# Reordering the start-up value projection, its scaling, transposes and hi/lo split across the tensor, vector and scalar engines

A Trainium2 kernel in raw Bass, reviewed for correctness before it was run.

## The reference

~~~python
import numpy as np
import jax
import jax.numpy as jnp
def _softmax(x, axis=-1):
    return jax.nn.softmax(x, axis=axis)
def _gelu(x):
    return jax.nn.gelu(x, approximate=True)
def _silu(x):
    return jax.nn.silu(x)
def _sigmoid(x):
    return jax.nn.sigmoid(x)
def _layernorm(x, axis=-1, eps=1e-05):
    m = jnp.mean(x, axis=axis, keepdims=True)
    v = jnp.var(x, axis=axis, keepdims=True)
    return (x - m) / jnp.sqrt(v + eps)
def _scatter_add(tgt, idx, src, axis=0):
    return tgt.at[idx].add(src)
def _segment_sum(src, seg, n):
    return jax.ops.segment_sum(src, seg, n)
kernel_name = 'mk_xattn_seq_d1_seqx_r2_015b94'
def setup_inputs(seed: int=0):
    np.random.seed(seed)
    _w = jnp.asarray
    def _rec_inputs():
        import jax
        import jax.numpy as jnp
        _rk = jax.random.key(seed)
        x = -0.0001108 + 0.9999 * jax.random.normal(jax.random.fold_in(_rk, 1), (2, 2048, 640), jnp.float32)
        _lenS = 2048 - jax.random.randint(jax.random.fold_in(_rk, 7), (2,), 0, max(1, 2048 // 4) + 1, jnp.int32)
        _lenS2 = 77 - jax.random.randint(jax.random.fold_in(_rk, 8), (2,), 0, max(1, 77 // 4) + 1, jnp.int32)
        _ctx_2048P = jax.random.normal(jax.random.fold_in(_rk, 11), (2, 16, 1024), jnp.float32)
        _ctx_2048c = jax.random.dirichlet(jax.random.fold_in(_rk, 511), 0.3 * jnp.ones((16,), jnp.float32), (2, 77))
        _ctx_2048t = jnp.einsum('bsk,bkd->bsd', _ctx_2048c, _ctx_2048P)
        _ctx_2048t = _ctx_2048t * jax.lax.rsqrt(jnp.mean(jnp.square(_ctx_2048t)) + 1e-12) * 0.953939
        ctx_2048 = -0.000395056 + 1.00006 * (_ctx_2048t + 0.3 * jax.random.normal(jax.random.fold_in(_rk, 611), (2, 77, 1024), jnp.float32))
        return (x, ctx_2048)
    x, ctx_2048 = _rec_inputs()
    def _L0_xattn_setup():
        import jax, jax.numpy as jnp
        import numpy as np
        NUM_HEADS = 20
        TEXT_LEN = 77
        IP_SCALE = 1.0
        def _attend(q, k, v, sm_scale):
            scores = jnp.einsum('bhsd,bhld->bhsl', q, k) * sm_scale
            probs = jax.nn.softmax(scores, axis=-1)
            return jnp.einsum('bhsl,bhld->bhsd', probs, v)
        def _split_heads(x, h):
            b, s, c = x.shape
            return x.reshape(b, s, h, c // h).transpose(0, 2, 1, 3)
        def _merge_heads(x):
            b, h, s, d = x.shape
            return x.transpose(0, 2, 1, 3).reshape(b, s, h * d)
        key = jax.random.key(seed)
        ks = jax.random.split(key, 8)
        B, S, C, CC, L = (8, 2048, 640, 1024, TEXT_LEN + 4)
        sd_q = 1.0 / np.sqrt(C)
        sd_kv = 1.0 / np.sqrt(CC)
        return {'hidden_states': jax.random.normal(ks[0], (B, S, C), jnp.float32), 'encoder_hidden_states': jax.random.normal(ks[1], (B, L, CC), jnp.float32), 'Wq': jax.random.normal(ks[2], (C, C), jnp.float32) * sd_q, 'Wk': jax.random.normal(ks[3], (C, CC), jnp.float32) * sd_kv, 'Wv': jax.random.normal(ks[4], (C, CC), jnp.float32) * sd_kv, 'Wk_ip': jax.random.normal(ks[5], (C, CC), jnp.float32) * sd_kv, 'Wv_ip': jax.random.normal(ks[6], (C, CC), jnp.float32) * sd_kv, 'Wo': jax.random.normal(ks[7], (C, C), jnp.float32) * sd_q, 'bo': jnp.zeros((C,), jnp.float32)}
    _L0_xattn_all = _L0_xattn_setup()
    _L0_xattn_in = {k: v for k, v in _L0_xattn_all.items() if k in ('Wq', 'Wk', 'Wv', 'Wk_ip', 'Wv_ip', 'Wo', 'bo')}
    del _L0_xattn_all
    return {'x': x, 'ctx_2048': ctx_2048, 'L0_xattn_Wq': _L0_xattn_in['Wq'], 'L0_xattn_Wk': _L0_xattn_in['Wk'], 'L0_xattn_Wv': _L0_xattn_in['Wv'], 'L0_xattn_Wk_ip': _L0_xattn_in['Wk_ip'], 'L0_xattn_Wv_ip': _L0_xattn_in['Wv_ip'], 'L0_xattn_Wo': _L0_xattn_in['Wo'], 'L0_xattn_bo': _L0_xattn_in['bo']}
def reference(x, ctx_2048, L0_xattn_Wq, L0_xattn_Wk, L0_xattn_Wv, L0_xattn_Wk_ip, L0_xattn_Wv_ip, L0_xattn_Wo, L0_xattn_bo):
    import jax
    import jax.numpy as jnp
    def _L0_xattn_ref(hidden_states, encoder_hidden_states, Wq, Wk, Wv, Wk_ip, Wv_ip, Wo, bo):
        import jax, jax.numpy as jnp
        import numpy as np
        NUM_HEADS = 20
        TEXT_LEN = 77
        IP_SCALE = 1.0
        def _attend(q, k, v, sm_scale):
            scores = jnp.einsum('bhsd,bhld->bhsl', q, k) * sm_scale
            probs = jax.nn.softmax(scores, axis=-1)
            return jnp.einsum('bhsl,bhld->bhsd', probs, v)
        def _split_heads(x, h):
            b, s, c = x.shape
            return x.reshape(b, s, h, c // h).transpose(0, 2, 1, 3)
        def _merge_heads(x):
            b, h, s, d = x.shape
            return x.transpose(0, 2, 1, 3).reshape(b, s, h * d)
        residual = hidden_states
        B, S, C = hidden_states.shape
        H = NUM_HEADS
        D = C // H
        sm_scale = 1.0 / jnp.sqrt(jnp.asarray(D, hidden_states.dtype))
        text = encoder_hidden_states[:, :TEXT_LEN, :]
        ip = encoder_hidden_states[:, TEXT_LEN:, :]
        q = _split_heads(hidden_states @ Wq.T, H)
        k = _split_heads(text @ Wk.T, H)
        v = _split_heads(text @ Wv.T, H)
        out_text = _merge_heads(_attend(q, k, v, sm_scale))
        k_ip = _split_heads(ip @ Wk_ip.T, H)
        v_ip = _split_heads(ip @ Wv_ip.T, H)
        out_ip = _merge_heads(_attend(q, k_ip, v_ip, sm_scale))
        out = out_text + IP_SCALE * out_ip
        out = out @ Wo.T + bo
        return out + residual
    x = _L0_xattn_ref(x, ctx_2048, L0_xattn_Wq, L0_xattn_Wk, L0_xattn_Wv, L0_xattn_Wk_ip, L0_xattn_Wv_ip, L0_xattn_Wo, L0_xattn_bo)
    return x
_drawn_inputs = setup_inputs
def setup_inputs(seed=0):
    import zlib
    import numpy as np
    out = dict(_drawn_inputs(seed))
    spreads = {'L0_xattn_bo': (0.0, 0.1)}
    factors = {}
    for name, (base, spread) in spreads.items():
        noise = np.random.default_rng([zlib.crc32(name.encode()), seed]).standard_normal(out[name].shape)
        drawn = base * np.exp(spread * noise) if base else spread * noise
        out[name] = jnp.asarray(drawn.astype(out[name].dtype))
    for name, factor in factors.items():
        out[name] = (out[name] * factor).astype(out[name].dtype)
    return out
~~~

## The kernel before

This version passed the check below.

~~~python
import numpy as np
from contextlib import ExitStack
import concourse.bass as bass
from concourse import mybir
F32 = mybir.dt.float32
F32R = mybir.dt.float32r
F16 = mybir.dt.float16
ALU = mybir.AluOpType
ACT = mybir.ActivationFunctionType
AX_X = mybir.AxisListType.X
HEADS = 20
P = 128
TB = 512
def xattn_kernel(nc, x, ctx, wq, wk, wv, wo, bo, out):
    NB, _, G, _ = x.shape
    C = G * P
    HG = HEADS // G
    D = C // HEADS
    CC = ctx.shape[1]
    BL = ctx.shape[2]
    B = 2
    L = BL // B
    BPB = NB // B
    NU = NB * G
    TT = TB // P
    SCALE = float(D) ** -0.5
    TINY = 1e-30
    RS = 3
    KR = 3 * D + 1
    def exists(t):
        return not isinstance(t, int) or 0 <= t < NB
    def shift(t, g, n):
        return t + (g + n) // G, (g + n) % G
    def nth(t, g):
        return t * G + g
    def slot_uses(t, g):
        return t * len(range(g % RS, G, RS)) + g // RS + 1
    def slot_before(t, g):
        back = next(n for n in range(1, 2 * G) if (g - n) % G % RS == g % RS)
        return shift(t, g, -back)
    def out_tiles(t, g):
        if isinstance(t, int):
            if (t, g) == (NB - 1, G - 2):
                return [(NB - 2, G - 3), (NB - 2, G - 2)]
            if (t, g) == (NB - 1, G - 1):
                return [(NB - 2, G - 1)]
            if t >= NB or (t, g) < (1, 1):
                return []
        return [(t - 1, g - 1) if g >= 1 else (t - 2, G - 1)]
    def filling(t, g):
        return isinstance(t, int) and t * G + g <= G
    def value_group(t, g):
        return (nth(t, g) + 1,) if isinstance(t, int) and -1 <= nth(t, g) < G - 1 else ()
    def wo_chunks(t, g):
        return {0: (0, 1), G - 1: ()}.get(g, (g + 1,)) if isinstance(t, int) and t == 0 else ()
    def is_last(t):
        return isinstance(t, int) and t == NB - 1
    def x_split_at(t, g):
        return t + 1 if g == 3 and exists(t) and exists(t + 1) and not isinstance(t, int) or (
            g == 3 and isinstance(t, int) and 1 <= t < NB - 1) else None
    def attn_split_at(t, g):
        if isinstance(t, int) and (t, g) == (NB - 1, G - 1):
            return NB - 1, (0, 1, 2)
        if isinstance(t, int) and t == NB:
            return NB - 1, (3, 4) if g == 0 else ()
        return (t - 1, range(G)) if g == 0 and exists(t - 1) else (t, ())
    def run(engine, step, first, end):
        for g in (G - 2, G - 1):
            step(-1, g)
        for t in range(first):
            for g in range(G):
                step(t, g)
        for t in range(first, end):
            for g in range(G):
                step(t, g)
        for t in range(end, NB):
            for g in range(G):
                step(t, g)
        step(NB, 0)
    LOOP = (2, NB - 2)
    LOOP_PE = (BPB + 1, NB - 1)
    DVE_CHUNKS, POOL_CHUNKS = (1, 3), (0, 2, 4)
    DVE_HEADS, POOL_HEADS = (0,), (1, 2, 3)
    TOP_ACT, TOP_DVE = (0, 1, 2), (3,)
    with ExitStack() as stack:
        def sb(name, shape, dt, into=stack):
            return into.enter_context(nc.sbuf_tensor(name, shape, dt))
        def sem(name):
            return stack.enter_context(nc.semaphore(name))
        def sems(name, n):
            return [sem(f"{name}{i}") for i in range(n)]
        wq_hi = sb("wq_hi", [P, G, C], F32R)
        with ExitStack() as start_up:
            wq_sb = sb("wq_sb", [P, G, C], F32, start_up)
        wq_lo = sb("wq_lo", [P, G, C], F32R)
        wo_hi = sb("wo_hi", [P, G, C], F32R)
        with ExitStack() as start_up:
            wo_sb = sb("wo_sb", [P, G, C], F32, start_up)
        wo_lo = sb("wo_lo", [P, G, C], F32R)
        k_packed = sb("k_packed", [P, G, HG, BL], F32R)
        k_diag = sb("k_diag", [P, G, B, HG * L], F32R)
        v_hi = sb("v_hi", [L, B, C], F16)
        v_lo = sb("v_lo", [L, B, C], F16)
        v_scale = sb("v_scale", [P, G], F32)
        v_inv = sb("v_inv", [P, G], F32)
        bias = sb("bias", [P, G], F32)
        ident = sb("ident", [P, P], F32)
        ones = sb("ones", [L, D], F16)
        x_f = sb("x_f", [P, G, TB], F32)
        x_hi = sb("x_hi", [P, G, TB], F32R)
        x_lo = sb("x_lo", [P, G, TB], F32R)
        q_hi = sb("q_hi", [P, RS, TB], F32R)
        q_lo = sb("q_lo", [P, RS, TB], F32R)
        q_packed = sb("q_packed", [P, RS, HG, TB], F32R)
        mx = sb("mx", [P, RS, HG, TT], F32)
        mxT = sb("mxT", [HG * TT, RS, P], F32R)
        with ExitStack() as start_up:
            wk_sb = sb("wk_sb", [P, CC, C], F32, start_up)
            k_hi = sb("k_hi", [P, G, BL], F32R, start_up)
            k_lo = sb("k_lo", [P, G, BL], F32R, start_up)
        p_f = sb("p_f", [L, HG, TB], F32)
        p_hi = sb("p_hi", [L, HG, TB], F16)
        p_lo = sb("p_lo", [L, HG, TB], F16)
        rden = sb("rden", [P, TB], F32)
        attn = sb("attn", [P, G, TB], F32)
        with ExitStack() as start_up:
            wv_sb = sb("wv_sb", [P, CC, C], F32, start_up)
            ctx_sb = sb("ctx_sb", [P, CC, BL], F32, start_up)
            vT = sb("vT", [P, BL], F32, start_up)
        attn_hi = sb("attn_hi", [P, G, TB], F32R)
        attn_lo = sb("attn_lo", [P, G, TB], F32R)
        x_res = sb("x_res", [P, RS, TB], F32)
        out_sb = sb("out_sb", [P, RS, TB], F32)
        def bank(name):
            return stack.enter_context(nc.psum_tensor(name, [P, 512], F32))
        ps_q, ps_o, ps_pv, ps_den = bank("ps_q"), bank("ps_o"), bank("ps_pv"), bank("ps_den")
        ps_s = [bank("ps_s0"), bank("ps_s1")]
        ps_m = [bank("ps_m0"), bank("ps_m1")]
        ps_mT = ps_m[0][0:HG * TT, 512 - P:512]
        ps_k = [ps_s[0], ps_s[1], ps_pv, ps_den, ps_o]
        ps_v, ps_vt = ps_o[:, 0:BL], ps_o[0:L, 512 - B * P:512]
        ps_last = [ps_q, ps_m[0], ps_m[1], ps_o, ps_s[0]]
        def out_bank(t, k):
            if is_last(t):
                return ps_last[k]
            return ps_q if isinstance(t, int) and (t, k) == (NB - 2, G - 2) else ps_o
        ctx_in, bias_in = sem("ctx_in"), sem("bias_in")
        wq_in, wo_in, x_in = sems("wq_in", G), sems("wo_in", G), sems("x_in", G)
        wk_in, wv_in = sems("wk_in", CC), sems("wv_in", CC)
        kpack_in, ktop_done = sem("kpack_in"), sem("ktop_done")
        wq_hi_done, wq_lo_done = sem("wq_hi_done"), sem("wq_lo_done")
        wo_hi_done, wo_lo_done = sem("wo_hi_done"), sem("wo_lo_done")
        zero_done, const_done = sem("zero_done"), sem("const_done")
        kproj_done, khi_done, klo_done, diag_done = sem("kproj_done"), sem("khi_done"), sem("klo_done"), sem("diag_done")
        vproj_done, vscale_done, vT_done = sem("vproj_done"), sem("vscale_done"), sem("vT_done")
        vtr_done, vhi_done, vlo_done = sem("vtr_done"), sem("vhi_done"), sem("vlo_done")
        xhi_done, xlo_dve, xlo_pool = sem("xhi_done"), sem("xlo_dve"), sem("xlo_pool")
        q_chunks, qhi_done, qlo_done, qtop_act, qtop_dve = sem("q_chunks"), sem("qhi_done"), sem("qlo_done"), sem("qtop_act"), sem("qtop_dve")
        pack_in = sems("pack_in", RS)
        PACK = 16 * (2 * HG + 1)
        ms_done, max_done, mT_done, mT_copied = sem("ms_done"), sem("max_done"), sem("mT_done"), sem("mT_copied")
        s_done, pf_done, phi_done = sem("s_done"), sem("pf_done"), sem("phi_done")
        plo_dve, plo_pool = sem("plo_dve"), sem("plo_pool")
        pv_done, rden_done, norm_done = sem("pv_done"), sem("rden_done"), sem("norm_done")
        ahi_done, alo_dve, alo_pool = sem("ahi_done"), sem("alo_dve"), sem("alo_pool")
        o_chunks, outs_done = sem("o_chunks"), sem("outs_done")
        res_in, out_in = sems("res_in", RS), sems("out_in", RS)
        last_done, last_in = sem("last_done"), sem("last_in")
        block = stack.enter_context(nc.Block())
        @block.sync
        def _(sp):
            def load_x(t, chunks):
                for c in chunks:
                    if exists(t - 1):
                        sp.wait_ge(q_chunks, G * nth(t - 1, 0) + c + 1)
                    sp.dma_start(x_f[:, c, :], x[t, :, c, :]).then_inc(x_in[c], 16)
            sp.dma_start(ctx_sb[:, :, :], ctx).then_inc(ctx_in, 16)
            sp.dma_start(bias[:, :], bo).then_inc(bias_in, 16)
            for c in range(CC):
                sp.dma_start(wk_sb[:, c, :], wk[:, c, :]).then_inc(wk_in[c], 16)
            load_x(0, range(G))
            for c in range(G):
                sp.dma_start(wq_sb[:, c, :], wq[:, c, :]).then_inc(wq_in[c], 16)
            for c in range(CC):
                sp.dma_start(wv_sb[:, c, :], wv[:, c, :]).then_inc(wv_in[c], 16)
            for row, src, done in ((D, k_hi, khi_done), (2 * D, k_lo, klo_done)):
                sp.wait_ge(done, G)
                for i in range(HG):
                    sp.dma_start(k_packed[row:row + D, :, i, :].bitcast(F32),
                                 src[D * i:D * (i + 1), :, :].bitcast(F32)).then_inc(kpack_in, 16)
            def load_max(t, g):
                sp.wait_ge(mT_copied, nth(t, g) + 1)
                sp.dma_start(q_packed[3 * D:KR, g % RS, :, :].bitcast(F32).rearrange("o i (a c) -> o (i a) c", c=P),
                             mxT[:, g % RS, :].bitcast(F32)).then_inc(pack_in[g % RS], 16)
            def pack_q(t, g):
                for row, src, done in ((2 * D, q_hi, qhi_done), (D, q_lo, qlo_done)):
                    sp.wait_ge(done, nth(t, g) + 1)
                    for i in range(HG):
                        sp.dma_start(q_packed[row:row + D, g % RS, i, :].bitcast(F32),
                                     src[D * i:D * (i + 1), g % RS, :].bitcast(F32)).then_inc(pack_in[g % RS], 16)
            def step(t, g):
                if exists(shift(t, g, 1)[0]):
                    load_max(*shift(t, g, 1))
                xt = t + 2 if g == G - 1 else t + 1
                if exists(xt) and not (isinstance(xt, int) and xt == 0):
                    early = isinstance(xt, int) and xt == 1
                    load_x(xt, ({G - 1: (0, 1), 0: (2, 3), 1: (4,)} if early else
                                {G - 1: (0,), 0: (1,), 1: (2,), 2: (3, 4)}).get(g, ()))
                for c in wo_chunks(t, g):
                    sp.dma_start(wo_sb[:, c, :], wo[:, c, :]).then_inc(wo_in[c], 16)
                if exists(shift(t, g, 2)[0]):
                    pack_q(*shift(t, g, 2))
            run(sp, step, *LOOP)
        @block.gpsimd
        def _(pool):
            nc.gpsimd.memset(k_diag[:, :, :, :].bitcast(F32), 0.0).then_inc(const_done, 1)
            pool.wait_ge(const_done, 1)
            nc.gpsimd.memset(k_packed[3 * D:KR, :, :, :].bitcast(F32), -1.0).then_inc(const_done, 1)
            pool.wait_ge(const_done, 2)
            nc.gpsimd.memset(ones[:, :], 1.0).then_inc(const_done, 1)
            pool.wait_ge(const_done, 3)
            nc.gpsimd.memset(ident[:, :], 0.0).then_inc(zero_done, 1)
            pool.wait_ge(zero_done, 1)
            nc.gpsimd.affine_select(out=ident[:, :], in_=ident[:, :], compare_op=ALU.not_equal, fill=1.0,
                                    base=0, pattern=[[-1, P]], channel_multiplier=1).then_inc(const_done, 1)
            def x_low(t, chunks):
                for c in chunks:
                    pool.wait_ge(xhi_done, G * t + c + 1)
                    nc.gpsimd.tensor_tensor(x_lo[:, c, :], x_f[:, c, :], x_hi[:, c, :].bitcast(F32),
                                            ALU.subtract).then_inc(xlo_pool, 1)
            def p_low(t, g, i):
                pool.wait_ge(phi_done, HG * nth(t, g) + i + 1)
                pool.wait_ge(pf_done, HG * nth(t, g) + i + 1)
                if exists(shift(t, g, -1)[0]):
                    pool.wait_ge(pv_done, nth(t, g))
                nc.gpsimd.tensor_tensor(p_lo[:, i, :], p_f[:, i, :], p_hi[:, i, :],
                                        ALU.subtract).then_inc(plo_pool, 1)
            def attn_low(t, chunks):
                for c in chunks:
                    pool.wait_ge(ahi_done, G * t + c + 1)
                    nc.gpsimd.tensor_tensor(attn_lo[:, c, :], attn[:, c, :], attn_hi[:, c, :].bitcast(F32),
                                            ALU.subtract).then_inc(alo_pool, 1)
            x_low(0, POOL_CHUNKS)
            for i in range(HG):
                pool.wait_ge(khi_done, G)
                if i >= 1:
                    pool.wait_ge(ktop_done, i)
                nc.gpsimd.tensor_copy(k_packed[0:D, :, i, :],
                                      k_hi[D * i:D * (i + 1), :, :].bitcast(F32)).then_inc(ktop_done, 1)
            def wo_low(c):
                pool.wait_ge(wo_hi_done, c + 1)
                nc.gpsimd.tensor_tensor(wo_lo[:, c, :], wo_sb[:, c, :], wo_hi[:, c, :].bitcast(F32),
                                        ALU.subtract).then_inc(wo_lo_done, 1)
            def step(t, g):
                xt, (at, chunks) = x_split_at(t, g), attn_split_at(t, g)
                mine = [c for c in POOL_CHUNKS if c in chunks]
                if xt is not None:
                    x_low(xt, POOL_CHUNKS[:2])
                if exists(t):
                    p_low(t, g, 1)
                if xt is not None:
                    x_low(xt, POOL_CHUNKS[2:])
                attn_low(at, mine[:1])
                if exists(t):
                    p_low(t, g, 2)
                    p_low(t, g, 3)
                attn_low(at, mine[1:])
                if isinstance(t, int) and (t, g) == (0, 2):
                    x_low(1, POOL_CHUNKS)
                for c in wo_chunks(*shift(t, g, -1)):
                    wo_low(c)
            run(pool, step, *LOOP)
        @block.scalar
        def _(act):
            def x_high(t, chunks):
                for c in chunks:
                    act.wait_ge(x_in[c], 16 * (t + 1))
                    if exists(t - 1):
                        act.wait_ge(q_chunks, G * nth(t - 1, G - 1) + c + 1)
                    nc.scalar.copy(x_hi[:, c, :], x_f[:, c, :]).then_inc(xhi_done, 1)
            def start_k():
                for g in range(G):
                    act.wait_ge(kproj_done, g + 1)
                    nc.scalar.copy(k_hi[:, g, :], ps_k[g][:, 0:BL]).then_inc(khi_done, 1)
            def diagonal_k(b, heads):
                act.wait_ge(const_done, 1)
                act.wait_ge(khi_done, G)
                for i in heads:
                    rows = slice(D * i, D * (i + 1))
                    nc.scalar.copy(k_diag[rows, :, b, L * i:L * (i + 1)],
                                   k_hi[rows, :, L * b:L * (b + 1)].bitcast(F32)).then_inc(diag_done, 1)
            def w_high(w_in, w_sb, w_hi, done, chunks):
                for c in chunks:
                    act.wait_ge(w_in[c], 16)
                    nc.scalar.copy(w_hi[:, c, :], w_sb[:, c, :]).then_inc(done, 1)
            def v_high(g):
                act.wait_ge(vtr_done, B * (g + 1))
                nc.scalar.copy(v_hi[:, :, P * g:P * (g + 1)],
                               ps_vt.rearrange("l (b c) -> l b c", b=B)).then_inc(vhi_done, 1)
            def q_high(t, g):
                act.wait_ge(q_chunks, G * (nth(t, g) + 1))
                if exists(slot_before(t, g)[0]):
                    act.wait_ge(s_done, HG * (nth(*slot_before(t, g)) + 1))
                nc.scalar.copy(q_hi[:, g % RS, :], ps_q[:, :]).then_inc(qhi_done, 1)
            def q_top(t, g):
                act.wait_ge(qhi_done, nth(t, g) + 1)
                for i in TOP_ACT:
                    nc.scalar.copy(q_packed[0:D, g % RS, i, :],
                                   q_hi[D * i:D * (i + 1), g % RS, :].bitcast(F32)).then_inc(qtop_act, 1)
            def attn_high(t, chunks):
                for c in chunks:
                    act.wait_ge(norm_done, G * t + c + 1)
                    if exists(t - 1):
                        act.wait_ge(o_chunks, G * nth(t - 1, G - 1) + c + 1)
                    nc.scalar.copy(attn_hi[:, c, :], attn[:, c, :]).then_inc(ahi_done, 1)
            def exponentials(t, g, i):
                act.wait_ge(s_done, HG * nth(t, g) + i + 1)
                if exists(shift(t, g, -1)[0]):
                    if i in DVE_HEADS:
                        act.wait_ge(plo_dve, len(DVE_HEADS) * (nth(t, g) - 1) + DVE_HEADS.index(i) + 1)
                    else:
                        act.wait_ge(plo_pool, len(POOL_HEADS) * (nth(t, g) - 1) + POOL_HEADS.index(i) + 1)
                nc.scalar.activation(p_f[:, i, :], ps_s[i % 2][0:L, :], ACT.Exp,
                                     scale=SCALE).then_inc(pf_done, 1)
                if exists(shift(t, g, -1)[0]):
                    act.wait_ge(pv_done, nth(t, g))
                nc.scalar.activation(p_hi[:, i, :], ps_s[i % 2][0:L, :], ACT.Exp,
                                     scale=SCALE).then_inc(phi_done, 1)
            def copy_max(t, g):
                act.wait_ge(mT_done, nth(t, g) + 1)
                if exists(slot_before(t, g)[0]):
                    act.wait_ge(s_done, HG * (nth(*slot_before(t, g)) + 1))
                nc.scalar.copy(mxT[:, g % RS, :], ps_mT).then_inc(mT_copied, 1)
            def load_residual(t, k):
                if is_last(t):
                    return
                if exists(slot_before(t, k)[0]):
                    act.wait_ge(outs_done, nth(*slot_before(t, k)) + 1)
                act.dma_start(x_res[:, k % RS, :], x[t, :, k, :]).then_inc(res_in[k % RS], 16)
            def store(t, k):
                act.wait_ge(outs_done, nth(t, k) + 1)
                if is_last(t):
                    act.dma_start(out[t, k], x_f[:, k, :]).then_inc(last_in, 16)
                    return
                act.dma_start(out[t, k], out_sb[:, k % RS, :]).then_inc(out_in[k % RS], 16)
            x_high(0, range(G))
            w_high(wq_in, wq_sb, wq_hi, wq_hi_done, (0, 1, 2))
            start_k()
            w_high(wq_in, wq_sb, wq_hi, wq_hi_done, (3, 4))
            diagonal_k(0, range(HG))
            def step(t, g):
                xt, (at, chunks) = x_split_at(t, g), attn_split_at(t, g)
                if xt is not None:
                    x_high(xt, range(0, 3))
                if exists(t):
                    exponentials(t, g, 0)
                    exponentials(t, g, 1)
                for tile in out_tiles(*shift(t, g, -1)):
                    store(*tile)
                if xt is not None:
                    x_high(xt, range(3, G))
                attn_high(at, [c for c in (0, 1) if c in chunks])
                if exists(t):
                    exponentials(t, g, 2)
                if exists(shift(t, g, 1)[0]):
                    copy_max(*shift(t, g, 1))
                if exists(t):
                    exponentials(t, g, 3)
                for v in value_group(t, g):
                    v_high(v)
                attn_high(at, [c for c in (2, 3) if c in chunks])
                if exists(shift(t, g, 1)[0]):
                    q_top(*shift(t, g, 1))
                for tile in out_tiles(*shift(t, g, 1)):
                    load_residual(*tile)
                attn_high(at, [c for c in (4,) if c in chunks])
                if exists(shift(t, g, 2)[0]):
                    q_high(*shift(t, g, 2))
                if isinstance(t, int) and (t, g) == (0, 2):
                    x_high(1, range(G))
                if isinstance(t, int) and (t, g) == (-1, G - 2):
                    diagonal_k(1, range(HG))
                w_high(wo_in, wo_sb, wo_hi, wo_hi_done, wo_chunks(*shift(t, g, -1)))
            run(act, step, *LOOP)
            for k in range(G):
                store(NB - 1, k)
            for i in range(RS):
                act.wait_ge(out_in[i], 16 * (NB - 1) * len(range(i, G, RS)))
            act.wait_ge(last_in, 16 * G)
        @block.vector
        def _(dve):
            def start_k():
                for g in range(G):
                    dve.wait_ge(khi_done, g + 1)
                    nc.vector.tensor_tensor(k_lo[:, g, :], ps_k[g][:, 0:BL], k_hi[:, g, :].bitcast(F32),
                                            ALU.subtract).then_inc(klo_done, 1)
            def wq_low(chunks):
                for c in chunks:
                    dve.wait_ge(wq_hi_done, c + 1)
                    nc.vector.tensor_tensor(wq_lo[:, c, :], wq_sb[:, c, :],
                                            wq_hi[:, c, :].bitcast(F32), ALU.subtract).then_inc(wq_lo_done, 1)
            def scale_v(g):
                dve.wait_ge(vproj_done, g + 1)
                nc.vector.tensor_reduce(v_scale[:, g:g + 1], ps_v, AX_X, ALU.max,
                                        apply_absolute_value=True).then_inc(vscale_done, 1)
                dve.wait_ge(vscale_done, 3 * g + 1)
                nc.vector.tensor_scalar(v_scale[:, g:g + 1], v_scale[:, g:g + 1], TINY, None,
                                        ALU.max).then_inc(vscale_done, 1)
                dve.wait_ge(vscale_done, 3 * g + 2)
                nc.vector.reciprocal(v_inv[:, g:g + 1], v_scale[:, g:g + 1]).then_inc(vscale_done, 1)
                dve.wait_ge(vscale_done, 3 * g + 3)
                nc.vector.tensor_scalar(vT[:, :], ps_v, v_inv[:, g:g + 1], None, ALU.mult).then_inc(vT_done, 1)
            def v_low(g):
                dve.wait_ge(vhi_done, g + 1)
                nc.vector.tensor_tensor(v_lo[:, :, P * g:P * (g + 1)], ps_vt.rearrange("l (b c) -> l b c", b=B),
                                        v_hi[:, :, P * g:P * (g + 1)], ALU.subtract).then_inc(vlo_done, 1)
            def x_low(t, chunks):
                for c in chunks:
                    dve.wait_ge(xhi_done, G * t + c + 1)
                    nc.vector.tensor_tensor(x_lo[:, c, :], x_f[:, c, :], x_hi[:, c, :].bitcast(F32),
                                            ALU.subtract).then_inc(xlo_dve, 1)
            def q_low(t, g):
                dve.wait_ge(qhi_done, nth(t, g) + 1)
                nc.vector.tensor_tensor(q_lo[:, g % RS, :], ps_q[:, :], q_hi[:, g % RS, :].bitcast(F32),
                                        ALU.subtract).then_inc(qlo_done, 1)
            def q_top(t, g):
                dve.wait_ge(qhi_done, nth(t, g) + 1)
                for i in TOP_DVE:
                    nc.vector.tensor_copy(q_packed[0:D, g % RS, i, :],
                                          q_hi[D * i:D * (i + 1), g % RS, :].bitcast(F32)).then_inc(qtop_dve, 1)
            def reduce_max(t, g, tt):
                dve.wait_ge(ms_done, TT * nth(t, g) + tt + 1)
                if exists(slot_before(t, g)[0]):
                    dve.wait_ge(mT_done, nth(*slot_before(t, g)) + 1)
                nc.vector.tensor_reduce(mx[:, g % RS, :, tt],
                                        ps_m[tt % 2][:, 0:HG * L].rearrange("p (h k) -> p h k", k=L),
                                        AX_X, ALU.max).then_inc(max_done, 1)
            def p_low(t, g, i):
                dve.wait_ge(phi_done, HG * nth(t, g) + i + 1)
                dve.wait_ge(pf_done, HG * nth(t, g) + i + 1)
                nc.vector.tensor_tensor(p_lo[:, i, :], p_f[:, i, :], p_hi[:, i, :],
                                        ALU.subtract).then_inc(plo_dve, 1)
            def invert_den(t, g, half):
                cols = slice(TB // 2 * half, TB // 2 * (half + 1))
                dve.wait_ge(pv_done, nth(t, g) + 1)
                nc.vector.reciprocal(rden[:, cols], ps_den[:, cols]).then_inc(rden_done, 1)
            def normalise(t, g):
                dve.wait_ge(rden_done, 2 * (nth(t, g) + 1))
                if exists(t - 1):
                    if g in DVE_CHUNKS:
                        dve.wait_ge(alo_dve, len(DVE_CHUNKS) * (t - 1) + DVE_CHUNKS.index(g) + 1)
                    else:
                        dve.wait_ge(alo_pool, len(POOL_CHUNKS) * (t - 1) + POOL_CHUNKS.index(g) + 1)
                nc.vector.scalar_tensor_tensor(attn[:, g, :], ps_pv[:, :], v_scale[:, g:g + 1], rden[:, :],
                                               ALU.mult, ALU.mult).then_inc(norm_done, 1)
            def attn_low(t, c):
                dve.wait_ge(ahi_done, G * t + c + 1)
                nc.vector.tensor_tensor(attn_lo[:, c, :], attn[:, c, :], attn_hi[:, c, :].bitcast(F32),
                                        ALU.subtract).then_inc(alo_dve, 1)
            def finish_out(t, k):
                if is_last(t):
                    dve.wait_ge(last_done, k + 1)
                    nc.vector.scalar_tensor_tensor(x_f[:, k, :], out_bank(t, k)[:, :], bias[:, k:k + 1],
                                                   x_f[:, k, :], ALU.add, ALU.add).then_inc(outs_done, 1)
                    return
                dve.wait_ge(o_chunks, G * (nth(t, k) + 1))
                dve.wait_ge(res_in[k % RS], 16 * slot_uses(t, k))
                if exists(slot_before(t, k)[0]):
                    dve.wait_ge(out_in[k % RS], 16 * slot_uses(*slot_before(t, k)))
                nc.vector.scalar_tensor_tensor(out_sb[:, k % RS, :], out_bank(t, k)[:, :], bias[:, k:k + 1],
                                               x_res[:, k % RS, :], ALU.add, ALU.add).then_inc(outs_done, 1)
            x_low(0, DVE_CHUNKS)
            wq_low(range(G))
            start_k()
            dve.wait_ge(bias_in, 16)
            def step(t, g):
                xt, (at, chunks) = x_split_at(t, g), attn_split_at(t, g)
                last_t, last_g = shift(t, g, -1)
                if isinstance(t, int) and t == NB:
                    attn_low(at, 3)
                if xt is not None:
                    x_low(xt, DVE_CHUNKS[:1])
                if exists(shift(t, g, 1)[0]):
                    reduce_max(*shift(t, g, 1), 0)
                    reduce_max(*shift(t, g, 1), 1)
                if exists(t):
                    p_low(t, g, 0)
                if exists(shift(t, g, 1)[0]):
                    reduce_max(*shift(t, g, 1), 2)
                    reduce_max(*shift(t, g, 1), 3)
                if xt is not None:
                    x_low(xt, DVE_CHUNKS[1:])
                if exists(last_t):
                    invert_den(last_t, last_g, 0)
                for v in value_group(t, g):
                    scale_v(v)
                if exists(last_t):
                    invert_den(last_t, last_g, 1)
                for v in value_group(t, g):
                    v_low(v)
                if exists(last_t):
                    normalise(last_t, last_g)
                if exists(shift(t, g, 1)[0]):
                    q_top(*shift(t, g, 1))
                for tile in out_tiles(t, g):
                    finish_out(*tile)
                if 1 in chunks:
                    attn_low(at, 1)
                if exists(shift(t, g, 2)[0]):
                    q_low(*shift(t, g, 2))
                if 1 in chunks and 3 in chunks:
                    attn_low(at, 3)
                if isinstance(t, int) and (t, g) == (0, 2):
                    x_low(1, DVE_CHUNKS)
            run(dve, step, *LOOP)
            for k in range(G):
                finish_out(NB - 1, k)
        @block.tensor
        def _(pe):
            def start_k():
                pe.wait_ge(ctx_in, 16)
                for c in range(CC):
                    pe.wait_ge(wk_in[c], 16)
                    for g in range(G):
                        last = nc.tensor.matmul(ps_k[g][:, 0:BL], wk_sb[:, c, P * g:P * (g + 1)], ctx_sb[:, c, :],
                                                start=(c == 0), stop=(c == CC - 1))
                        if c == CC - 1:
                            last.then_inc(kproj_done, 1)
            def project_v(g):
                if g == 0:
                    pe.wait_ge(klo_done, G)
                else:
                    pe.wait_ge(vT_done, g)
                for c in range(CC):
                    pe.wait_ge(wv_in[c], 16)
                    last = nc.tensor.matmul(ps_v, wv_sb[:, c, P * g:P * (g + 1)], ctx_sb[:, c, :],
                                            start=(c == 0), stop=(c == CC - 1))
                last.then_inc(vproj_done, 1)
            def transpose_v(g):
                pe.wait_ge(const_done, 4)
                pe.wait_ge(vT_done, g + 1)
                if g >= 1:
                    pe.wait_ge(vlo_done, g)
                for b in range(B):
                    nc.tensor.transpose(ps_vt[:, P * b:P * (b + 1)], vT[:, L * b:L * (b + 1)],
                                        ident[:, :]).then_inc(vtr_done, 1)
            def project(ps, w_hi, w_lo, a_hi, a_lo, k, chunks, ready, done):
                for c in chunks:
                    ready(c)
                    for n, (w, a) in enumerate(((w_hi, a_hi), (w_lo, a_hi), (w_hi, a_lo))):
                        last = nc.tensor.matmul(ps[:, :], w[:, c, P * k:P * (k + 1)], a[:, c, :],
                                                start=(c == 0 and n == 0), stop=(c == G - 1 and n == 2))
                    last.then_inc(done, 1)
            def wait_chunk(hi, lo_dve, lo_pool, t, c):
                pe.wait_ge(hi, G * t + c + 1)
                if c in DVE_CHUNKS:
                    pe.wait_ge(lo_dve, len(DVE_CHUNKS) * t + DVE_CHUNKS.index(c) + 1)
                else:
                    pe.wait_ge(lo_pool, len(POOL_CHUNKS) * t + POOL_CHUNKS.index(c) + 1)
            def project_q(t, g, chunks):
                def ready(c):
                    if isinstance(t, int) and (t, g) == (0, 0):
                        pe.wait_ge(wq_hi_done, c + 1)
                        pe.wait_ge(wq_lo_done, c + 1)
                    if g == 0:
                        wait_chunk(xhi_done, xlo_dve, xlo_pool, t, c)
                if chunks[0] == 0 and exists(shift(t, g, -1)[0]):
                    pe.wait_ge(qlo_done, nth(t, g))
                project(ps_q, wq_hi, wq_lo, x_hi, x_lo, g, chunks, ready, q_chunks)
            def max_scores(t, g, tt, b):
                if tt == 0:
                    pe.wait_ge(qhi_done, nth(t, g) + 1)
                if tt >= 2:
                    pe.wait_ge(max_done, TT * nth(t, g) + tt - 1)
                elif exists(shift(t, g, -1)[0]):
                    pe.wait_ge(max_done, TT * (nth(t, g) - 1) + tt + 3)
                    pe.wait_ge(mT_copied, nth(t, g))
                nc.tensor.matmul(ps_m[tt % 2][:, 0:HG * L], q_hi[:, g % RS, P * tt:P * (tt + 1)],
                                 k_diag[:, g, b, :], start=True, stop=True).then_inc(ms_done, 1)
            def transpose_max(t, g):
                pe.wait_ge(max_done, TT * (nth(t, g) + 1))
                nc.tensor.transpose(ps_mT, mx[:, g % RS, :, :].rearrange("p i t -> p (i t)"),
                                    ident[:, :]).then_inc(mT_done, 1)
            def scores(t, g, i, b):
                if i == 0:
                    pe.wait_ge(pack_in[g % RS], PACK * slot_uses(t, g))
                    pe.wait_ge(qtop_act, len(TOP_ACT) * (nth(t, g) + 1))
                    pe.wait_ge(qtop_dve, len(TOP_DVE) * (nth(t, g) + 1))
                if i >= 2 or exists(shift(t, g, -1)[0]):
                    pe.wait_ge(phi_done, HG * nth(t, g) + i - 1)
                nc.tensor.matmul(ps_s[i % 2][0:L, :], k_packed[0:KR, g, i, L * b:L * (b + 1)],
                                 q_packed[0:KR, g % RS, i, :], start=True, stop=True).then_inc(s_done, 1)
            def values(t, g, b):
                def attend(v, p, **flags):
                    for i in range(HG):
                        nc.tensor.matmul(ps_pv[D * i:D * (i + 1), :], v[:, b, P * g + D * i:P * g + D * (i + 1)],
                                         p[:, i, :], tile_position=(0, D * i), **flags)
                def add_up(p, **flags):
                    for i in range(HG):
                        last = nc.tensor.matmul(ps_den[D * i:D * (i + 1), :], ones[:, :], p[:, i, :],
                                                tile_position=(0, D * i), **flags)
                    return last
                pe.wait_ge(phi_done, HG * (nth(t, g) + 1))
                if exists(shift(t, g, -1)[0]):
                    pe.wait_ge(norm_done, nth(t, g))
                attend(v_hi, p_hi, start=True, stop=False)
                attend(v_lo, p_hi, start=False, stop=False)
                add_up(p_hi, start=True, stop=False)
                pe.wait_ge(plo_dve, len(DVE_HEADS) * (nth(t, g) + 1))
                pe.wait_ge(plo_pool, len(POOL_HEADS) * (nth(t, g) + 1))
                attend(v_hi, p_lo, start=False, stop=True)
                add_up(p_lo, start=False, stop=True).then_inc(pv_done, 1)
            def project_out(t, k, chunks):
                def ready(c):
                    if k == 0:
                        wait_chunk(ahi_done, alo_dve, alo_pool, t, c)
                if chunks[0] == 0 and out_bank(t, k) is ps_q:
                    pe.wait_ge(qlo_done, NU)
                elif chunks[0] == 0 and exists(shift(t, k, -1)[0]):
                    pe.wait_ge(outs_done, nth(t, k))
                project(out_bank(t, k), wo_hi, wo_lo, attn_hi, attn_lo, k, chunks, ready, o_chunks)
            def last_tiles(c):
                wait_chunk(ahi_done, alo_dve, alo_pool, NB - 1, c)
                for k in range(G):
                    if c == 0 and k == 0:
                        pe.wait_ge(outs_done, nth(NB - 2, G - 1))
                    if c == 0 and k == 1:
                        pe.wait_ge(max_done, TT * NU)
                        pe.wait_ge(mT_copied, NU)
                    if c == 0 and k == 3:
                        pe.wait_ge(outs_done, nth(NB - 1, 0))
                    if c == 0 and k == 4:
                        pe.wait_ge(phi_done, HG * NU)
                    for n, (w, a) in enumerate(((wo_hi, attn_hi), (wo_lo, attn_hi), (wo_hi, attn_lo))):
                        last = nc.tensor.matmul(ps_last[k][:, :], w[:, c, P * k:P * (k + 1)], a[:, c, :],
                                                start=(c == 0 and n == 0), stop=(c == G - 1 and n == 2))
                    if c == G - 1:
                        last.then_inc(last_done, 1)
            start_k()
            def batch(t):
                return t // BPB if isinstance(t, int) else B - 1
            def step(t, g):
                max_t, max_g = shift(t, g, 1)
                last_t, last_g = shift(t, g, -1)
                tiles = out_tiles(t, g)
                fill = filling(t, g) and (t, g) != (-1, G - 2)
                if isinstance(t, int) and t == -1 and g == G - 1:
                    pe.wait_ge(diag_done, HG)
                    pe.wait_ge(klo_done, G)
                if isinstance(t, int) and (t, g) == (0, 0):
                    pe.wait_ge(kpack_in, 16 * 2 * HG)
                    pe.wait_ge(ktop_done, HG)
                if isinstance(t, int) and (t, g) == (1, 1):
                    pe.wait_ge(wo_hi_done, G)
                    pe.wait_ge(wo_lo_done, G)
                    pe.wait_ge(diag_done, HG * B)
                if exists(max_t) and fill:
                    max_scores(max_t, max_g, 0, batch(max_t))
                    max_scores(max_t, max_g, 1, batch(max_t))
                if exists(last_t) and not fill:
                    values(last_t, last_g, batch(last_t))
                if exists(t):
                    scores(t, g, 0, batch(t))
                    scores(t, g, 1, batch(t))
                if exists(last_t) and fill:
                    pe.wait_ge(vlo_done, nth(t, g))
                    values(last_t, last_g, batch(last_t))
                if exists(max_t) and not fill:
                    max_scores(max_t, max_g, 0, batch(max_t))
                    max_scores(max_t, max_g, 1, batch(max_t))
                if fill:
                    project_q(*shift(t, g, 2), (0,))
                if tiles:
                    project_out(*tiles[0], (0, 1))
                if exists(max_t):
                    max_scores(max_t, max_g, 2, batch(max_t))
                    max_scores(max_t, max_g, 3, batch(max_t))
                if exists(t):
                    scores(t, g, 2, batch(t))
                if fill:
                    for v in value_group(t, g):
                        project_v(v)
                    transpose_max(max_t, max_g)
                if tiles:
                    project_out(*tiles[0], (2, 3))
                if exists(t):
                    scores(t, g, 3, batch(t))
                if fill:
                    project_q(*shift(t, g, 2), (1,))
                    for v in value_group(t, g):
                        transpose_v(v)
                    project_q(*shift(t, g, 2), (2, 3, 4))
                elif exists(max_t):
                    transpose_max(max_t, max_g)
                if tiles:
                    project_out(*tiles[0], (4,))
                if exists(shift(t, g, 2)[0]) and not fill:
                    project_q(*shift(t, g, 2), range(G))
                for tile in tiles[1:]:
                    project_out(*tile, range(G))
                if isinstance(t, int) and (t, g) == (NB - 1, G - 1):
                    last_tiles(0)
                if isinstance(t, int) and t == NB:
                    for c in range(1, G):
                        last_tiles(c)
            run(pe, step, *LOOP_PE)
def kernel(x, ctx_2048, L0_xattn_Wq, L0_xattn_Wk, L0_xattn_Wv, L0_xattn_Wk_ip, L0_xattn_Wv_ip, L0_xattn_Wo,
           L0_xattn_bo):
    import concourse.bacc as bacc
    from concourse.bass_utils import run_bass_kernel_spmd
    Bn, S, C = x.shape
    _, L, CC = ctx_2048.shape
    G = C // P
    NB = Bn * S // TB
    def w_layout(w):
        w = np.asarray(w)
        return np.ascontiguousarray(w.reshape(w.shape[0], -1, P).transpose(2, 1, 0))
    arrays = {
        "x": np.ascontiguousarray(np.asarray(x).reshape(NB, TB, G, P).transpose(0, 3, 2, 1)),
        "ctx": w_layout(np.asarray(ctx_2048).reshape(Bn * L, CC)),
        "wq": w_layout(L0_xattn_Wq),
        "wk": w_layout(L0_xattn_Wk),
        "wv": w_layout(L0_xattn_Wv),
        "wo": w_layout(L0_xattn_Wo),
        "bo": np.ascontiguousarray(np.asarray(L0_xattn_bo).reshape(G, P).T),
    }
    nc = bacc.Bacc("TRN2", target_bir_lowering=False, num_devices=1)
    aps = [nc.dram_tensor(f"in_{n}", a.shape, mybir.dt.from_np(a.dtype), kind="ExternalInput").ap()
           for n, a in arrays.items()]
    out = nc.dram_tensor("out", (NB, G, P, TB), F32, kind="ExternalOutput").ap()
    xattn_kernel(nc, *aps, out)
    r = run_bass_kernel_spmd(nc, [{f"in_{n}": a for n, a in arrays.items()}], core_ids=[0])
    got = r.results[0]["out"]
    return got.transpose(0, 3, 1, 2).reshape(Bn, S, C)
~~~

## The change

While the pipeline fills, the five value groups are projected, scaled, transposed and split into fp16 high and low parts in between the attention work. The change issues `project_v` and `scale_v` at the top of each step and `transpose_v` in the middle. `v_high` and `v_low` move earlier to match. The scaled value tile should then be ready when the tensor engine wants to transpose it, and the query projection can run as one unbroken run over chunks 1 to 4.

~~~diff
--- before.py
+++ after.py
@@ -361,14 +361,14 @@
                     x_high(xt, range(3, G))
                 attn_high(at, [c for c in (0, 1) if c in chunks])
                 if exists(t):
                     exponentials(t, g, 2)
+                for v in value_group(t, g):
+                    v_high(v)
                 if exists(shift(t, g, 1)[0]):
                     copy_max(*shift(t, g, 1))
                 if exists(t):
                     exponentials(t, g, 3)
-                for v in value_group(t, g):
-                    v_high(v)
                 attn_high(at, [c for c in (2, 3) if c in chunks])
                 if exists(shift(t, g, 1)[0]):
                     q_top(*shift(t, g, 1))
                 for tile in out_tiles(*shift(t, g, 1)):
@@ -479,8 +479,10 @@
                 if isinstance(t, int) and t == NB:
                     attn_low(at, 3)
                 if xt is not None:
                     x_low(xt, DVE_CHUNKS[:1])
+                for v in value_group(t, g):
+                    scale_v(v)
                 if exists(shift(t, g, 1)[0]):
                     reduce_max(*shift(t, g, 1), 0)
                     reduce_max(*shift(t, g, 1), 1)
                 if exists(t):
@@ -492,14 +494,11 @@
                     x_low(xt, DVE_CHUNKS[1:])
                 if exists(last_t):
                     invert_den(last_t, last_g, 0)
                 for v in value_group(t, g):
-                    scale_v(v)
+                    v_low(v)
                 if exists(last_t):
                     invert_den(last_t, last_g, 1)
-                for v in value_group(t, g):
-                    v_low(v)
-                if exists(last_t):
                     normalise(last_t, last_g)
                 if exists(shift(t, g, 1)[0]):
                     q_top(*shift(t, g, 1))
                 for tile in out_tiles(t, g):
@@ -653,8 +652,10 @@
                 if isinstance(t, int) and (t, g) == (1, 1):
                     pe.wait_ge(wo_hi_done, G)
                     pe.wait_ge(wo_lo_done, G)
                     pe.wait_ge(diag_done, HG * B)
+                for v in value_group(t, g):
+                    project_v(v)
                 if exists(max_t) and fill:
                     max_scores(max_t, max_g, 0, batch(max_t))
                     max_scores(max_t, max_g, 1, batch(max_t))
                 if exists(last_t) and not fill:
@@ -678,19 +679,16 @@
                 if exists(t):
                     scores(t, g, 2, batch(t))
                 if fill:
                     for v in value_group(t, g):
-                        project_v(v)
+                        transpose_v(v)
                     transpose_max(max_t, max_g)
                 if tiles:
                     project_out(*tiles[0], (2, 3))
                 if exists(t):
                     scores(t, g, 3, batch(t))
                 if fill:
-                    project_q(*shift(t, g, 2), (1,))
-                    for v in value_group(t, g):
-                        transpose_v(v)
-                    project_q(*shift(t, g, 2), (2, 3, 4))
+                    project_q(*shift(t, g, 2), range(1, G))
                 elif exists(max_t):
                     transpose_max(max_t, max_g)
                 if tiles:
                     project_out(*tiles[0], (4,))
~~~

## The check

The check is the build for the chip, then a run in the instruction-level simulator with its race detector on. The run must end, and the outputs must be finite and agree with the reference within bounds. The ways it can end:

A. it passes
B. a data race: two accesses to the same memory (SBUF, PSUM or DRAM) that nothing orders, a PSUM bank conflict among them
C. a semaphore race: a wait that different increments can meet, or an increment or clear that is not ordered with a wait and can change what the wait sees
D. deadlock or hang: instructions wait on each other for ever, whether the build finds the cycle, the simulator stops, or the run times out
E. NaN or inf turns up in an output or on the way
F. wrong values: finite, but they differ from the reference by more than the check allows
G. a read of memory that was never written or still holds another tile's data, or an access out of bounds
H. the build refuses the kernel: no space, an operand or instruction that the hardware rules do not allow, or a check of the builder such as low-precision accumulation
I. the chip stops the program with an error

## The review, before the run

Sizes: NB=8, G=5, HG=4, L=77, BL=154. Number the steps n = 5t+g. `value_group` gives group n+1 for n = -1..3, and `fill` holds for n = -1..5.

**Bank `ps_o`, the main risk.** `ps_v, ps_vt = ps_o[:, 0:BL], ps_o[0:L, 512 - B * P:512]` puts the projection (columns 0–153) and the transposes (columns 256–511) in one 2 KiB bank. They share partitions 0–76. The columns are disjoint, so no byte is shared. The Trainium skill's PSUM page says a TensorE write against a ScalarE or VectorE read of one bank and quadrant collides even on disjoint columns. So `project_v(n+1)` must come after both `v_high(n)` and `v_low(n)`.

The explicit wait in `project_v` is `pe.wait_ge(vT_done, g)`. It proves only that `scale_v(g-1)` has finished, which happens before `transpose_v(g-1)`.

Before the change, the missing order came indirectly. `project_v(n+1)` followed `max_scores(n+1, .., 2)`, which waits for `max_done` ≥ 4(n+1)+1. That increment is `reduce_max(n+1, 0)` in DVE step n, after `v_low(n)` in DVE step n-1. `v_low(n)` itself waits for `vhi_done`.

After the change, `project_v(n+1)` heads PE step n. The PE work between `transpose_v(n)` and it is:
- `transpose_max(n)` waits for `max_done` 4(n+1), which is `reduce_max(n,3)`. That now precedes `v_low(n)` in DVE step n-1.
- `scores(n-1,3)` waits for `phi_done` 4(n-1)+2, which is head 1. ACT does that before `v_high(n)`.
- `project_q(n+1, range(1, G))` has no wait, because its group is not 0 and its chunks do not begin at 0.
- At n=0, `kpack_in` and `ktop_done` concern the keys only.

Concretely, at n=0 `project_v(1)` needs `vT_done` ≥ 1, which `scale_v(0)` gives. `v_high(0)` waits for `vtr_done` 2 and `v_low(0)` for `vhi_done` 1. Nothing makes PE wait for either. The wait `pe.wait_ge(vlo_done, nth(t, g))` before `values` comes after `project_v` in the step, and at step n it covers only groups up to n-1. Groups 1 to 4 are all exposed. About a dozen 512-column matmuls usually separate the accesses in time, but that is not an ordering.

**`vT`.** `scale_v(n+1)` overwrites it after `vproj_done` n+2. That increment follows `transpose_v(n)` in PE order. Safe.

**`ps_v` bytes.** `project_v(n+1)` waits until `scale_v(n)` has read them. Safe.

**`ps_vt` bytes.** `transpose_v(g)` waits for `vlo_done` g and `vT_done` g+1. Safe, at bank level too.

**`v_hi` and `v_lo`.** `values(n-1)` at step n waits for `vlo_done` n. Safe.

**First and last use of `ps_o`.** `project_v(0)` waits for `klo_done` 5, which frees the bank from the keys. `project_out(0,0)` at n=6 follows the `vlo_done` 5 wait at n=5. Safe.

**Deadlock.** DVE step n starts on `project_v(n+1)`, which together with the PE work ahead of it needs only DVE work of step n-1 or earlier, `scale_v(n)` and `reduce_max(n,3)` among it. `v_low(n+1)` needs `v_high(n+1)`, which needs `exp(n,2)` and `transpose_v(n+1)`. Those need `scores(n,2)`, `vT_done` n+2 and `vlo_done` n+1, all available by then. `copy_max(n+1)` still follows `transpose_max(n+1)`. No cycle.

**Counts.** Each moved helper still runs five times: `vproj_done` 5, `vT_done` 5, `vtr_done` 10, `vhi_done` 5, `vlo_done` 5, `vscale_done` 15. `q_chunks` still gains five per group.

**SBUF overlays.** `attn_hi`, `attn_lo` and `x_res` reuse `wv_sb`, `ctx_sb` and `vT`. The first writes of `attn_hi` and `x_res` are in ACT step (1,0), after `v_high(4)` has waited for `vtr_done` 10; those of `attn_lo`, on GpSimd and VectorE, wait for `ahi_done`, which ACT raises after that. Safe.

**Numerics and build.** Same instructions, operands and dtypes. No accumulation group is open in `ps_o` when another start flag clears its bits.

The place that deserves the least trust is `project_v` for g ≥ 1, guarded only by `vT_done`. The remaining doubt is whether the detector judges banks by ordering or by actual overlap in time.

A 0.25, B 0.68, C 0.01, D 0.02, E 0.005, F 0.015, G 0.01, H 0.005, I 0.005.

Forecast: B

## The result

The version failed with a data race.

~~~text
PsumBankConflict: PSUM bank conflict (core 0): PE WRITE(ps_o) and the earlier Activation READ(ps_o) both use PSUM bank 1, partitions 0-31, and nothing orders them: the earlier instruction is Activation instruction #25 and engine PE is only synchronized with Activation instructions through #20. Two engines may not access one 2048-byte PSUM bank within the same 32-partition quadrant at the same time, reads included and whether or not their bytes overlap (here partitions 0-76 on Activation and 0-127 on PE): the bank is one single-ported RAM per partition and the hardware does not arbitrate. On trn2 the NEFF runs to completion and NRT reports TRAINIUM_NC_ERROR_TYPE_PSUM_COLLISION (NRT_EXEC_COMPLETED_WITH_ERR, code 1004), a colliding read can return corrupted data and a colliding Activation or DVE write is mostly dropped; measured for every pairing of a PE write, an Activation read or write and a DVE read or write in one block, clean across quadrants and across banks. Order the two with a semaphore wait, or put them on different banks. (neuron-cc's scheduler fences such pairs, in a pass concourse does not run; Tile serializes the accesses to each PSUM bank.)
Prior Instruction I-1299 : ACT TensorCopy wait:S[vtr_done]>=2 out=[dt.float16@v_hi_set:[[1280, 77], [640, 2], [1, 128]]] in=[dt.float32@ps_o_set+256:[[512, 77], [1, 256]]]  update:S[vhi_done]++1
Current Instruction I-4318 :  PE Matmult wait:S[wv_in0]>=16 out=[dt.float32@ps_o_set:[[512, 128], [1, 154]]] in=[dt.float32@ctx_sb_set:[[1232, 128], [1, 154]], dt.float32@wv_sb_set+128:[[5120, 128], [1, 128]]] start_tensor_calc=True stop_tensor_calc=False tile_size=(128, 128) tile_position=(0, 0) 
~~~

## The repair

A later version passed the same check. Against the failing version:

~~~diff
--- before.py
+++ after.py
@@ -529,7 +529,7 @@
                 if g == 0:
                     pe.wait_ge(klo_done, G)
                 else:
-                    pe.wait_ge(vT_done, g)
+                    pe.wait_ge(vlo_done, g)
                 for c in range(CC):
                     pe.wait_ge(wv_in[c], 16)
                     last = nc.tensor.matmul(ps_v, wv_sb[:, c, P * g:P * (g + 1)], ctx_sb[:, c, :],
@@ -538,8 +538,6 @@
             def transpose_v(g):
                 pe.wait_ge(const_done, 4)
                 pe.wait_ge(vT_done, g + 1)
-                if g >= 1:
-                    pe.wait_ge(vlo_done, g)
                 for b in range(B):
                     nc.tensor.transpose(ps_vt[:, P * b:P * (b + 1)], vT[:, L * b:L * (b + 1)],
                                         ident[:, :]).then_inc(vtr_done, 1)
~~~

## Which parts matter

Each of these was run through the same check:

- only the part of the repair at lines 532 to 532 (from `pe.wait_ge(vT_done, g)`) of the failing version: passed the check
- only the part of the repair at lines 541 to 542 (from `if g >= 1:`) of the failing version: failed with a data race, as before

## Why

**The fault.** `ps_v, ps_vt = ps_o[:, 0:BL], ps_o[0:L, 512 - B * P:512]` puts the value projection and the transposed values in one PSUM bank. Their columns do not overlap, but both use partitions 0–76. A PE write for one group must therefore be ordered after both reads of the previous group's `ps_vt`: `v_high` on ACT and `v_low` on DVE.

In the failing version `project_v(g)` for g ≥ 1 opens with `pe.wait_ge(vT_done, g)`. That count is raised by the last instruction of `scale_v(g-1)`. It says nothing about `v_high(g-1)` or `v_low(g-1)`, which come later.

**The reported pair.** The PE matmul reads `wv_sb_set+128` and waits on `wv_in0`. It is therefore c = 0, g = 1: `project_v(1)`, issued near the top of step (0,0). The ACT copy waits for `vtr_done` ≥ 2, so it is `v_high(0)` in step (-1,4).

Counting ACT instructions in code order:
- 5 `x_high`, 3 `w_high`, 5 `start_k`, 2 `w_high` and 4 `diagonal_k(0)` copies make 19.
- In step (-1,3), `q_high(0,0)` is #20 and `diagonal_k(1)` is #21–24.
- In step (-1,4), `v_high(0)` is #25.

PE's latest link to ACT is `pe.wait_ge(qhi_done, nth(t, g) + 1)` in `max_scores(0,0)`, which is #20. This matches "only synchronized with Activation instructions through #20".

Nothing between `transpose_v(0)` and `project_v(1)` on PE raises that:
- `transpose_max(0,0)` waits for `reduce_max(0,0,3)`, which precedes `v_low(0)` in DVE order.
- `project_q(*shift(t, g, 2), range(1, G))` for (0,1) waits for nothing.
- The key waits at (0,0) do not involve `v_high`.

**Why it passed before.** `project_v(1)` came after `max_scores` with tt = 2 in the same step, which waits for `max_done` ≥ 5. That is `reduce_max(0,1,0)` in DVE step (0,0), after `v_low(0)` in step (-1,4). `v_low(0)` itself waits for `v_high(0)`. Moving `project_v` to the head of the step removed this indirect order.

**The repair.** Replacing the wait by `pe.wait_ge(vlo_done, g)` removes the race. `vlo_done` ≥ g means `v_low(g-1)` has finished. That instruction waited for `vhi_done`, so `v_high(g-1)` has finished too. `v_high` waited for the transposes, and those waited for `vT_done`, so the protection of the old wait is kept. This is a real completion order and cures the fault; it does not only quiet the detector. The part run alone passed.

Dropping `if g >= 1:` and its wait from `transpose_v` is clean-up. `project_v(g)` now makes the same wait earlier on the same engine. Run alone, that deletion failed with a data race as before.

**Not settled.** The tool stopped at one pair. By reading, `v_low(0)` against `project_v(1)`, and the same pairs for groups 2 to 4, were equally unordered; no run shows them separately. Whether the accesses overlapped in simulated time is not shown; the message complains that nothing orders them.

## On a chip

It could do harm: the Trainium skill's PSUM page says a TensorE write and a ScalarE or VectorE read of one bank and quadrant collide if they fall together in time, even on disjoint columns, raise error 1004 and mostly return wrong data to the reader. That could corrupt `v_hi` or `v_lo`. Whether the timing on a chip would make the two overlap is not shown, since twelve projection matmuls stand between the transposes and the next `project_v`.

## The review in hindsight

The review was right. The deciding step was to see that the two views share a bank, and then to ask what `pe.wait_ge(vT_done, g)` proves: "It proves only that `scale_v(g-1)` has finished". It then listed every PE wait between `transpose_v(n)` and `project_v(n+1)` and found that none reached `v_high(n)` or `v_low(n)`. It worked the case n=0, which is the pair the tool reported.

It also named the indirect order through `max_done` that the old position had supplied. On the open doubt, whether the detector judges by ordering or by actual overlap, the message argues from order ("nothing orders them"); whether overlap in time also counted is not shown.

## What to carry to other kernels

When an instruction moves earlier within an engine's stream, list the waits it used to stand behind, because one of them may have been the only order against another engine. When two engines use two views of one PSUM bank, their accesses to a shared quadrant need an order even when the columns are disjoint. Check that the wait before a write covers every earlier access to the bank by each other engine, not just an earlier consumer of one of the views: here `vlo_done` covers both readers of `ps_vt` because `v_low` itself waits for `vhi_done`, while `vT_done` covers neither.
